# A change to a kernel

A Trainium2 kernel in raw Bass. Each change is traced through the code before it is run; then its result is given, and at the end why.

## The inputs

The reference program's inputs, by name, type and shape:

~~~text
x: float32 [32, 256, 384]
adj: bool [32, 256, 256]
L0_gnn_Wq: float32 [384, 384]
L0_gnn_bq: float32 [384]
L0_gnn_Wk: float32 [384, 384]
L0_gnn_bk: float32 [384]
L0_gnn_Wv: float32 [384, 384]
L0_gnn_bv: float32 [384]
L0_gnn_Wf: float32 [384, 384]
L0_gnn_bf: float32 [384]
L1_gnn_W: float32 [12, 384, 32]
L1_gnn_b: float32 [32]
L1_gnn_w_src: float32 [12, 32, 1]
L1_gnn_w_dst: float32 [12, 32, 1]
L1_gnn_H_w: float32 [384, 384]
L1_gnn_H_b: float32 [384]
~~~

## The kernel

This version passes the check below. Parts that the changes do not touch are left out, as marked.

~~~python
import concourse.bass as bass
from concourse import mybir
F32 = mybir.dt.float32
F32R = mybir.dt.float32r
BF16 = mybir.dt.bfloat16
U8 = mybir.dt.uint8
ALU = mybir.AluOpType
ACT = mybir.ActivationFunctionType
AX = mybir.AxisListType
P = 128
GRAPHS, NODES, H = 32, 256, 384
PAIRS = GRAPHS // 2
T = 2 * NODES // P
W = T * P
KC = H // P
NH, HD = 6, 64
AH, OD = 12, 32
E1 = OD + 1
UNITS = 2 * NH
SLOTS = 10
# ... lines 21 to 27 stand in the diff
SHIFT = 40.0
# ... lines 29 to 33 left out
        self.sem, self.per = nc.alloc_semaphore(name), per
    def upto(self, p, k):
        return p * self.per + k
def due(p, k):
    return not isinstance(p, int) or p > 0 or (p == 0 and k > 0)
class Chain:
    def __init__(self, nc, name):
        self.sem, self.per, self.count = nc.alloc_semaphore(name), None, 0
# ... lines 42 to 46 left out
    def link(self, eng, ins, p):
        self.count += 1
        ins.then_inc(self.sem, 1)
        eng.wait_ge(self.sem, (0 if isinstance(p, int) and p == 0 else p * self.per) + self.count)
def _banks():
    layer0 = [("A", c) for c in range(KC)] + PROJECTIONS + [("E", c) for c in range(KC)]
    for s in range(UNITS + 2):
        layer0 += [("S", s)] * (s < UNITS) + [("PT", s - 2)] * (s >= 2)
# ... lines 55 to 62 stand in the diff
    uses, totals = {}, []
    for lot in (layer0, layer1):
        last, count = {}, 0
# ... lines 66 to 75 left out
def graph_layers(nc, x, adj, adjT, Wq, Wk, Wv, Wf, W1, HwT, bq, bk, bv, bf, gb, w_src, w_dst, Hb, out):
# ... lines 77 to 82 left out
    w_names = ("Wq", "Wk", "Wv", "Wf", "W1", "Hw")
    w_dram = (Wq, Wk, Wv, Wf, W1, HwT)
    w_hi = {n: sb(n + "_hi", [P, KC, H], F32R) for n in w_names}
    w_lo = {n: sb(n + "_lo", [P, KC, H], F32R) for n in w_names}
    bf_b, Hb_b = sb("bf_b", [P, H]), sb("Hb_b", [P, H])
    wsrc_b, wdst_b, gb_b = sb("wsrc_b", [P, H]), sb("wdst_b", [P, H]), sb("gb_b", [P, OD])
    bq_c, bq8_c, bk_c, bv_c = sb("bq_c", [P, KC]), sb("bq8_c", [P, KC]), sb("bk_c", [P, KC]), sb("bv_c", [P, KC])
# ... lines 90 to 100 left out
    probs = sb("probs", [P, 4, 2, NODES])
    probsT = sb("probsT", [P, 2, 2, NODES])
    nmax, rsum, rinv = sb("nmax", [P, 4, 2]), sb("rsum", [P, 4, 2]), sb("rinv", [P, 4, 2])
# ... lines 104 to 107 left out
    hr, hy = sb("hr", [P, T, H]), sb("hy", [P, T, H])
    h1 = sb("h1", [P, T, AH, OD])
    gl = sb("gl", [P, T, H])
# ... lines 111 to 119 left out
    a_neg = sb("a_neg", [P, T, AH])
# ... lines 121 to 127 stand in the diff
    dinv = sb("dinv", [P, 2, NH])
    e_sb = sb("e_sb", [P, 2, H])
# ... lines 130 to 132 left out
    ctx = bank[3]
# ... lines 134 to 140 stand in the diff
    stat_done, rstd_done, ln1_done = sig("stat_done", 1), sig("rstd_done", 1), sig("ln1_done", T)
    xb_done, mask_done = sig("xb_done", 1), sig("mask_done", 1)
    hi_done, lo_done = sig("hi_done", KC), sig("lo_done", KC)
# ... lines 144 to 150 stand in the diff
    hr_done, hy_done = sig("hr_done", T), sig("hy_done", T)
    hi2_done, lo2_done = sig("hi2_done", KC), sig("lo2_done", KC)
    th_done, h1_done, gl_done, gate_done = sig("th_done", T), sig("h1_done", T), sig("gl_done", T), sig("gate_done", T)
# ... lines 154 to 160 left out
    e1_done, elu_done, w1_done, out_done, stored = (sig("e1_done", T), sig("elu_done", T), sig("w1_done", T),
# ... lines 162 to 164 left out
    chain_a2, chain_d2 = Chain(nc, "chain_a2"), Chain(nc, "chain_d2")
    def bank_of(name, k):
        return bank[USES[name, k][0]]
    def filled(name, k):
        return USES[name, k][1] + 1
# ... lines 170 to 176 left out
    def before(p, name, k):
        b, _, earlier = USES[name, k]
        if earlier[1:] == ("pair before",):
            what = ("acc", 0) if b in (6, 7) else earlier[0]
# ... lines 181 to 184 left out
    def used_before(p, name, k):
        signal, count, pair = before(p, name, k)
        return due(pair, count)
    def reader_done(p, name, k):
        signal, count, pair = before(p, name, k)
        return signal.sem, signal.upto(pair, count)
# ... lines 191 to 197 left out
    def sync_body(sp, pn, p0, p1, p2):
        if pn is not None:
            if due(pn - 1, 1):
                sp.wait_ge(ln1_done.sem, ln1_done.upto(pn - 1, T))
                settle(sp)
                sp.wait_ge(xb_done.sem, xb_done.upto(pn - 1, 1))
                settle(sp)
            sp.dma_start(x_sb[:, :, :], x_v[pn, :, :, :]).then_inc(x_in.sem, 16)
            if due(pn - 1, 1):
                sp.wait_ge(mask_done.sem, mask_done.upto(pn - 1, 1))
                settle(sp)
            sp.dma_start(adj_u[:, :, :], adj_v[pn, :, :, :]).then_inc(adj_in.sem, 16)
        if p2 is not None:
            for g in range(2):
# ... lines 212 to 218 stand in the diff
                settle(sp)
                sp.wait_ge(adjN_done.sem, adjN_done.upto(p0 - 1, 1))
                settle(sp)
            sp.dma_start(adjT_u[:, :, :], adjT_v[p0, :, :, :]).then_inc(adjT_in.sem, 16)
# ... lines 223 to 228 left out
    def project(o, name, t, c):
        return chunk_product(o[:, 0:H], c, hT_hi[:, c, seg(t)], hT_lo[:, c, seg(t)], w_hi[name][:, c, :], w_lo[name][:, c, :])
    def tensor_body(pe, p0, p1, p2):
        def s_rows(n, p):
            g, head = gat(n)
            if used_before(p, "SR", n):
                pe.wait_ge(*reader_done(p, "SR", n))
            o = bank_of("SR", n)
            for k in range(2):
                last = nc.tensor.matmul(o[:, k * NODES:(k + 1) * NODES], sel[:, head + k, :],
                                        sT[:, g * NODES:(g + 1) * NODES], start=True, stop=True)
            last.then_inc(use1.sem, 1)
        def gather(n, p):
            g, head = gat(n)
            first = head - head % NH
            if n == 0:
                pe.wait_ge(adjT_done.sem, adjT_done.upto(p, 1))
                pe.wait_ge(gl_done.sem, gl_done.upto(p, T))
                pe.wait_ge(h1_done.sem, h1_done.upto(p, T))
            elif n % 3 == 0:
                pe.wait_ge(acc_out.sem, acc_out.upto(p, 2 * (n // 3)))
            if n % 6 == 0:
                pe.wait_ge(x2_done.sem, x2_done.upto(p, 2 * g + 2))
            if n % 3 == 0:
                for i in range(2):
                    for j in range(2):
                        for part in range(3):
                            nc.tensor.matmul(acc[i][:, NH * E1:2 * NH * E1], adj_p[:, 2 * g + j, seg(i)],
                                             X[:, 2 * g + j, part, 1, first:first + NH, :],
                                             start=j == 0 and part == 0, stop=False, skip_group_check=True)
            pe.wait_ge(m_done.sem, m_done.upto(p, n + 1))
            for k in range(2):
                col = (head + k) % NH
                for i in range(2):
                    o = acc[i][:, 0:2 * NH * E1].rearrange("p (r h e) -> p r h e", r=2, h=NH)[:, :, col, :]
                    for j in range(2):
                        for part in range(3):
                            last = nc.tensor.matmul(o, Mp[:, n % 2, k, j, seg(i)], X[:, 2 * g + j, part, :, head + k, :],
                                                    start=False, stop=False, skip_group_check=True)
            last.then_inc(mm_done.sem, 1)
        def scores(n):
            c, g, side, head = unit(n)
            rows = slice(side * HD, (side + 1) * HD)
            if used_before(p0, "S", n):
                pe.wait_ge(*reader_done(p0, "S", n))
            o = bank_of("S", n)
            if n == 0:
                pe.wait_ge(q_done.sem, q_done.upto(p0, KC))
                pe.wait_ge(k_done.sem, k_done.upto(p0, KC))
# ... lines 278 to 284 left out
        def probs_T(n):
            if used_before(p0, "PT", n):
# ... lines 287 to 293 stand in the diff
            last.then_inc(use0.sem, 1)
        def context(n):
            c, g, side, head = unit(n)
            pe.wait_ge(pt_done.sem, pt_done.upto(p0, n + 1))
            if n == 0:
                pe.wait_ge(v_done.sem, v_done.upto(p0, T))
            if n == 0 and due(p0 - 1, KC):
                pe.wait_ge(clo_done.sem, clo_done.upto(p0 - 1, KC))
            if n % 4 == 0 and c > 0:
                pe.wait_ge(clo_done.sem, clo_done.upto(p0, c))
            for k in range(2):
                last = nc.tensor.matmul(ctx[side * HD:(side + 1) * HD, g * NODES:(g + 1) * NODES],
# ... lines 306 to 311 stand in the diff
                    pe.wait_ge(*reader_done(p0, "A", c))
                o = bank_of("A", c)
                for t in range(T):
                    if c == 0:
                        pe.wait_ge(ln1_done.sem, ln1_done.upto(p0, t + 1))
# ... lines 317 to 323 stand in the diff
            if p2 is not None and n + 1 < UNITS:
# ... lines 325 to 330 stand in the diff
                for c in range(KC):
                    if slot == 0:
# ... lines 333 to 341 left out
        if p1 is not None:
            for c in range(KC):
                if p0 is not None:
                    pe.wait_ge(*reader_done(p0, "E", c))
# ... lines 346 to 350 left out
                last.then_inc(e_filled.sem, 1)
# ... lines 352 to 370 stand in the diff
                settle(pe)
                o_b = bank_of("sT", 0)[:, :].bitcast(BF16)
                for t in range(T):
                    last = nc.tensor.transpose(o_b[0:3 * AH, seg(t)], s_parts[:, t, :], ident_b[:, :])
# ... lines 375 to 397 stand in the diff
                output(t, [KC - 1]).then_inc(use0.sem, 1)
            for t in range(3, T):
                pe.wait_ge(*reader_done(p0, "D", t))
                output(t, range(KC)).then_inc(use0.sem, 1)
    def vector_body(dve, pn, p0, p1, p2):
# ... lines 403 to 413 left out
        def neighbours(n, p):
            g, head = gat(n)
            dve.wait_ge(use1.sem, use1.upto(p, filled("SR", n)))
            if n >= 2:
                dve.wait_ge(mm_done.sem, mm_done.upto(p, n - 1))
            elif due(p - 1, UNITS):
                dve.wait_ge(mm_done.sem, mm_done.upto(p - 1, UNITS))
            o = bank_of("SR", n)
            for k in range(2):
                for j in range(2):
                    t = 2 * g + j
                    last = nc.vector.scalar_tensor_tensor(
                        Mp[:, n % 2, k, j, :], o[:, k * NODES:(k + 1) * NODES], d_neg[:, t, head + k:head + k + 1],
                        adj_n[:, t, :], ALU.is_ge, ALU.mult)
            last.then_inc(m_done.sem, 1)
        def acc_leave(q, p):
            g, hf = q // 2, q % 2
            heads = slice(hf * NH, (hf + 1) * NH)
            dve.wait_ge(mm_done.sem, mm_done.upto(p, 3 * q + 3))
            if q > 0:
                dve.wait_ge(f_done.sem, f_done.upto(p, 2 * q))
            elif due(p - 1, 2 * T):
                dve.wait_ge(f_done.sem, f_done.upto(p - 1, 2 * T))
            for i in range(2):
                t = 2 * g + i
                left, right = acc[i][:, 0:NH * E1], acc[i][:, NH * E1:2 * NH * E1]
                nc.vector.tensor_tensor(part1[:, i, :, :], left.rearrange("p (h e) -> p h e", h=NH),
                                        a_neg[:, t, heads].unsqueeze(2).broadcast_to([P, NH, E1]), ALU.mult)
                nc.vector.tensor_tensor(part2[:, i, :, :], right.rearrange("p (h e) -> p h e", h=NH),
                                        e_out[:, t, 1, heads].unsqueeze(2).broadcast_to([P, NH, E1]),
                                        ALU.mult).then_inc(acc_out.sem, 1)
        def divide(q, p, chain):
            g, hf = q // 2, q % 2
            heads = slice(hf * NH, (hf + 1) * NH)
            for i in range(2):
                dve.wait_ge(num_done.sem, num_done.upto(p, 2 * q + i + 1))
                last = nc.vector.reciprocal(dinv[:, i, :], part1[:, i, :, OD])
            chain.link(dve, last, p)
            for i in range(2):
                nc.vector.tensor_tensor(h1[:, 2 * g + i, heads, :], part1[:, i, :, 0:OD],
                                        dinv[:, i, :].unsqueeze(2).broadcast_to([P, NH, OD]),
                                        ALU.mult).then_inc(f_done.sem, 1)
        def elu(t):
            dve.wait_ge(e1_done.sem, e1_done.upto(p2, t + 1))
            v = h1[:, t, :, :].rearrange("p h e -> p (h e)")
            nc.vector.scalar_tensor_tensor(v, e_sb[:, t % 2, :], -1.0, v, ALU.add, ALU.max).then_inc(elu_done.sem, 1)
        def mix(tiles):
            for t in tiles:
                dve.wait_ge(w1_done.sem, w1_done.upto(p2, t + 1))
                dve.wait_ge(gate_done.sem, gate_done.upto(p2, t + 1))
                v = h1[:, t, :, :].rearrange("p h e -> p (h e)")
                last = nc.vector.scalar_tensor_tensor(v, gl[:, t, :], 1.0, v, ALU.add, ALU.mult)
# ... lines 466 to 472 stand in the diff
            nc.vector.scalar_tensor_tensor(cT_lo[:, c, :], ctx[:, :], bv_c[:, c:c + 1], cT_hi[:, c, :].bitcast(F32),
                                           ALU.add, ALU.subtract).then_inc(clo_done.sem, 1)
        if p0 is not None:
            for c in range(KC):
                dve.wait_ge(use0.sem, use0.upto(p0, filled("A", c)))
# ... lines 478 to 480 left out
                                               ALU.max, ALU.subtract).then_inc(lo_done.sem, 1)
# ... lines 482 to 489 stand in the diff
                dve.wait_ge(y_done.sem, y_done.upto(p1, T))
# ... lines 491 to 493 left out
                settle(dve)
# ... lines 495 to 505 stand in the diff
                if p0 is not None:
                    dve.wait_ge(use0.sem, use0.upto(p0, filled("A", KC - 1)))
                for t in range(T):
                    nc.vector.tensor_scalar(hn[:, t, :], y[:, t, :], mv2[:, t, 0:1], rstd2[:, t:t + 1],
# ... lines 510 to 517 stand in the diff
                o = bank_of("E", c)
# ... lines 519 to 543 stand in the diff
                nc.vector.tensor_reduce(sd[:, t, :], tw[:, t % 2, :, :], AX.X, ALU.add).then_inc(sd_done.sem, 1)
            if pn is not None and s == 0:
                dve.wait_ge(x_in.sem, x_in.upto(pn, 16))
# ... lines 547 to 553 left out
            if p1 is not None and s == 2:
                dve.wait_ge(adjT_in.sem, adjT_in.upto(p1, 16))
                nc.vector.tensor_scalar(adj_n[:, :, :], adjT_u[:, :, :], -1.0, None, ALU.mult).then_inc(adjN_done.sem, 1)
            if pn is not None and s == 3:
                dve.wait_ge(stat_done.sem, stat_done.upto(pn, 1))
# ... lines 559 to 567 left out
            if p1 is not None and s == 4:
# ... lines 569 to 576 left out
                nc.vector.tensor_scalar(d_neg[:, :, :], d_of, -1.0, None, ALU.mult).then_inc(dneg_done.sem, 1)
            if p1 is not None and s == 5:
# ... lines 579 to 584 left out
                nc.vector.scalar_tensor_tensor(e_in[:, :, 1, :], u_sb[:, :, :], LEAK, m_sb[:, :, :], ALU.mult, ALU.subtract)
                nc.vector.tensor_tensor(e_in[:, :, 2, :].rearrange(by_graph, c=2), d4, D4, ALU.subtract).then_inc(ein_done.sem, 1)
# ... lines 587 to 594 stand in the diff
                nc.vector.tensor_tensor(G[:, t % 2, 0, :, 0:OD], h1[:, t, :, :],
# ... lines 596 to 608 stand in the diff
                                        X[:, t, 0, :, :, :].rearrange(flat), ALU.subtract).then_inc(r_done.sem, 1)
            if p1 is not None and s == FIRST + 5:
# ... lines 611 to 617 stand in the diff
                    dve.wait_ge(xb_done.sem, xb_done.upto(p0, 1))
                if t == 0 and due(p0 - 1, T):
                    dve.wait_ge(hy_done.sem, hy_done.upto(p0 - 1, T))
                nc.vector.tensor_tensor(y[:, t, :], o[:, 0:H], xb[:, t, :], ALU.add).then_inc(y_done.sem, 1)
    def scalar_body(act, p0, p1, p2):
# ... lines 623 to 626 left out
        def context_high(c):
            act.wait_ge(pv_done.sem, pv_done.upto(p0, 4 * c + 4))
            nc.scalar.activation(cT_hi[:, c, :], ctx[:, :], ACT.Identity, bias=bv_c[:, c:c + 1]).then_inc(chi_done.sem, 1)
        if p0 is not None:
            for c in range(KC):
                act.wait_ge(use0.sem, use0.upto(p0, filled("A", c)))
                o = bank_of("A", c)
                nc.scalar.activation(hT_hi[:, c, :], o[:, :], ACT.Relu).then_inc(hi_done.sem, 1)
        for slot in range(SLOTS + 1):
            if p0 is not None and 0 <= slot - 1 < SLOTS:
                what, k = PROJECTIONS[slot - 1]
                act.wait_ge(use0.sem, use0.upto(p0, filled(what, k)))
                o = bank_of(what, k)
                if what == "Q":
                    nc.scalar.activation(qT[:, k, :], o[:, :], ACT.Identity, bias=bq8_c[:, k:k + 1],
                                         scale=float(HD) ** -0.5).then_inc(q_done.sem, 1)
                elif what == "K":
# ... lines 644 to 650 stand in the diff
                    if t >= 2:
                        act.wait_ge(elu_done.sem, elu_done.upto(p2, t - 1))
                    elif due(p2 - 1, T):
# ... lines 654 to 656 left out
                for t in tiles:
                    nc.scalar.activation(e_sb[:, t % 2, :], e_sb[:, t % 2, :], ACT.Exp, scale=-1.0).then_inc(e1_done.sem, 1)
        if p1 is not None:
            for c in range(KC):
                act.wait_ge(e_filled.sem, e_filled.upto(p1, c + 1))
# ... lines 662 to 673 stand in the diff
                if s >= 4:
                    act.wait_ge(use0.sem, use0.upto(p0, filled("PT", s - 4)))
                elif due(p0 - 1, 1):
                    act.wait_ge(use0.sem, use0.upto(p0 - 1, filled("PT", UNITS - 1)))
                for q in range(2):
# ... lines 679 to 686 stand in the diff
                if s == 0 and due(p1 - 1, T):
                    act.wait_ge(elu_done.sem, elu_done.upto(p1 - 1, T))
# ... lines 689 to 696 stand in the diff
                act.wait_ge(use0.sem, use0.upto(p0, filled("PT", n)))
                o = bank_of("PT", n)
                if n >= 2:
                    act.wait_ge(pv_done.sem, pv_done.upto(p0, n - 1))
                elif due(p0 - 1, UNITS):
# ... lines 702 to 715 stand in the diff
                act.wait_ge(adjT_in.sem, adjT_in.upto(p1, 16))
                if due(p1 - 1, UNITS):
                    act.wait_ge(mm_done.sem, mm_done.upto(p1 - 1, UNITS))
                nc.scalar.activation(adj_p[:, :, :], adjT_u[:, :, :], ACT.Copy).then_inc(adjT_done.sem, 1)
            if p1 is not None and s == 5:
                act.wait_ge(ein_done.sem, ein_done.upto(p1, 1))
# ... lines 722 to 739 stand in the diff
        if p0 is not None:
            context_high(KC - 1)
    def gpsimd_body(pool, pn, p0, p1, p2):
# ... lines 743 to 747 left out
        def sum_parts(q, p):
            for i in range(2):
                pool.wait_ge(acc_out.sem, acc_out.upto(p, 2 * q + i + 1))
                nc.gpsimd.tensor_tensor(part1[:, i, :, :].rearrange(flat), part1[:, i, :, :].rearrange(flat),
                                        part2[:, i, :, :].rearrange(flat), ALU.add).then_inc(num_done.sem, 1)
        def add_bias(g, p):
            for t in (2 * g, 2 * g + 1):
                pool.wait_ge(f_done.sem, f_done.upto(p, 4 * g + 2 + t % 2 + 1))
# ... lines 756 to 765 stand in the diff
                    pool.wait_ge(use0.sem, use0.upto(p0 - 1, filled("S", UNITS - 1)))
                settle(pool)
                nc.gpsimd.tensor_scalar(mask[:, :, :], adj_u[:, :, :], -MASKED, MASKED, ALU.mult, ALU.add).then_inc(mask_done.sem, 1)
            if p1 is not None and slot == 1:
                pool.wait_ge(stat2_done.sem, stat2_done.upto(p1, 1))
# ... lines 771 to 778 stand in the diff
            if p0 is not None and slot == 2:
                if due(p0 - 1, T):
# ... lines 781 to 785 left out
        for s in range(STEPS):
            if pn is not None and s == 1:
                pool.wait_ge(stat_done.sem, stat_done.upto(pn, 1))
# ... lines 789 to 791 left out
            if p1 is not None and s < T:
# ... lines 793 to 799 left out
                nc.gpsimd.tensor_tensor(tw[:, s % 2, AH:2 * AH, :].rearrange(flat), th_f,
                                        wdst_b[:, :], ALU.mult).then_inc(tw_done.sem, 1)
            if p1 is not None and s == 4:
# ... lines 803 to 828 stand in the diff
        @block.sync
# ... lines 830 to 844 stand in the diff
            with sp.Fori(3, PAIRS - 1) as i:
                sync_body(sp, i + 1, i, i - 1, i - 2)
            sync_body(sp, None, PAIRS - 1, PAIRS - 2, PAIRS - 3)
            sync_body(sp, None, None, PAIRS - 1, PAIRS - 2)
            sync_body(sp, None, None, None, PAIRS - 1)
            for g in range(2):
# ... lines 851 to 858 stand in the diff
            with pe.Fori(3, PAIRS) as i:
                tensor_body(pe, i, i - 1, i - 2)
            tensor_body(pe, None, PAIRS - 1, PAIRS - 2)
# ... lines 862 to 876 stand in the diff
            with dve.Fori(3, PAIRS - 1) as i:
                vector_body(dve, i + 1, i, i - 1, i - 2)
            vector_body(dve, None, PAIRS - 1, PAIRS - 2, PAIRS - 3)
            vector_body(dve, None, None, PAIRS - 1, PAIRS - 2)
            vector_body(dve, None, None, None, PAIRS - 1)
# ... lines 882 to 891 stand in the diff
# ... lines 892 to 896 left out
        def _(pool):
# ... lines 898 to 907 left out
            for j in range(3):
                nc.gpsimd.affine_select(out=sel[:, :, :], in_=sel[:, :, :], compare_op=ALU.not_equal, fill=1.0,
                                        base=-AH * j, pattern=[[-1, AH], [0, P]], channel_multiplier=1).then_inc(set_up, 1)
# ... lines 911 to 917 stand in the diff
# ... lines 918 to 948 left out
~~~

## The check

Each version is built for the chip and then run in the instruction-level simulator with its race detector on. The run must end, and the outputs must be finite and agree with the reference within bounds. A version can fail by a data race, a semaphore race, a deadlock, NaN or inf, wrong values, a read of memory that it has not written, or a refusal by the build. The simulator fills memory that was never written with NaN and refuses most reads of bytes that still belong to an earlier tile. The race detector takes semaphore waits and drains, with what follows from them, as order. Queue order serves between TensorE's matmuls and transposes, except in the row-tile case below; on another engine it does not order a compute instruction's write after an earlier compute instruction's read, whatever the distance. It also counts as data races, when nothing orders them, two engines on one PSUM bank and 32-partition quadrant, reads included; two matmuls from different row tiles of one tiling mode into one bank and quadrant; and two Pool instructions in which different Q7 cores both read or both write the same 16 partitions, the cores being counted from each operand's start partition. A wait on an engine's compute instruction covers its earlier compute instructions. Most reads of SBUF or PSUM bytes last written under another tensor's name are refused, padding included.

## Change 1, to the kernel above

~~~diff
--- before.py
+++ after.py
@@ -21,7 +21,9 @@
 PROJECTIONS = [("Q", c) for c in range(KC)] + [("K", c) for c in range(KC)] + [("V", t) for t in range(T)]
 STEPS = UNITS + 3
 FIRST = 9
-EARLY = 5
+EARLY = 6
+GATE = 3
+FACTORS = (6, 7, 9, 11)
 EPS = 1e-5
 MASKED = -9000000000000000.0
 LEAK = 0.2
@@ -55,8 +57,8 @@
     layer0 += [("D", t) for t in range(T)]
     layer0 = [(x, n % 3) for n, x in enumerate(layer0)]
     layer1 = []
-    for t in range(T):
-        layer1 += [("h", t), ("gate", t)]
+    for s in range(GATE + T):
+        layer1 += [("h", s)] * (s < T) + [("gate", s - GATE)] * (s >= GATE)
     layer1 += [("sT", 0)]
     layer1 = [(x, 4 + n % 4) for n, x in enumerate(layer1)]
     layer1 += [(("SR", n), 4 + (n + 1) % 2) for n in range(UNITS)]
@@ -121,7 +123,8 @@
     G = sb("G", [P, 2, 2, AH, E1])
     g_flat = G[:, :, :, :, :].rearrange("p s r h e -> p (s r h e)")
     tw = g_flat[:, 0:4 * H].rearrange("p (s h e) -> p s h e", s=2, e=OD)
-    stage = g_flat[:, 0:KC * H].rearrange("p (c n) -> p c n", c=KC)
+    stage = [y[:, 0:KC, :], hr[:, 0:KC, :], hy[:, 0:KC, :], gl[:, 0:KC, :], h1[:, 0:KC, :, :].rearrange("p c h e -> p c (h e)"),
+             g_flat[:, 0:KC * H].rearrange("p (c n) -> p c n", c=KC)]
     X = sb("X", [P, T, 3, 2, AH, E1], BF16)
     Mp = sb("Mp", [P, 2, 2, 2, NODES], BF16)
     part1, part2 = sb("part1", [P, 2, NH, E1]), sb("part2", [P, 2, NH, E1])
@@ -134,7 +137,8 @@
     acc = [bank[6], bank[7]]
     def sig(name, per):
         return Signal(nc, name, per)
-    w_in, w_hi_done, w_lo_done = sig("w_in", 0), sig("w_hi_done", 0), sig("w_lo_done", 0)
+    w_in = [sig("w_in_" + n, 0) for n in w_names]
+    w_hi_done, w_lo_done = sig("w_hi_done", 0), sig("w_lo_done", 0)
     rows_in, consts = sig("rows_in", 0), sig("consts", 0)
     x_in, adj_in, adjT_in = sig("x_in", 16), sig("adj_in", 16), sig("adjT_in", 16)
     use0, use1 = sig("use0", USES0), sig("use1", USES1)
@@ -144,7 +148,8 @@
     e_filled = sig("e_filled", KC)
     q_done, k_done, v_done = sig("q_done", KC), sig("k_done", KC), sig("v_done", T)
     max_done, exp_done, rinv_done = sig("max_done", UNITS), sig("exp_done", 2 * UNITS), sig("rinv_done", UNITS)
-    pn_done, pt_done, pv_done = sig("pn_done", 2 * UNITS), sig("pt_done", UNITS), sig("pv_done", UNITS)
+    pn0_done, pn1_done = sig("pn0_done", UNITS), sig("pn1_done", UNITS)
+    pt_done, pv_done = sig("pt_done", UNITS), sig("pv_done", UNITS)
     chi_done, clo_done, y_done = sig("chi_done", KC), sig("clo_done", KC), sig("y_done", T)
     adjT_done, adjN_done = sig("adjT_done", 1), sig("adjN_done", 1)
     stat2_done, rstd2_done, ln2_done = sig("stat2_done", 1), sig("rstd2_done", 1), sig("ln2_done", T)
@@ -212,7 +217,7 @@
                 sp.wait_ge(out_done.sem, out_done.upto(p2, 2 * g + 2))
                 settle(sp)
                 sp.dma_start(out_v[p2, :, 2 * g:2 * g + 2, :],
-                             h1[:, 2 * g:2 * g + 2, :, :].rearrange("p t h e -> p t (h e)")).then_inc(stored[g].sem, 16)
+                             hy[:, 2 * g:2 * g + 2, :]).then_inc(stored[g].sem, 16)
         if p0 is not None:
             if due(p0 - 1, 2):
                 sp.wait_ge(adjT_done.sem, adjT_done.upto(p0 - 1, 1))
@@ -287,7 +292,8 @@
                 pe.wait_ge(*reader_done(p0, "PT", n))
             o = bank_of("PT", n)
             for q in range(2):
-                pe.wait_ge(pn_done.sem, pn_done.upto(p0, 2 * n + q + 1))
+                pn = (pn0_done, pn1_done)[q]
+                pe.wait_ge(pn.sem, pn.upto(p0, n + 1))
                 for k in range(2):
                     last = nc.tensor.transpose(o[:, k * NODES + q * P:k * NODES + (q + 1) * P],
                                                probs[:, n % 4, q, seg(k)], ident[:, :])
@@ -306,6 +312,8 @@
                                         v_sb[:, 2 * g + k, head * HD:(head + 1) * HD], probsT[:, n % 2, k, :],
                                         start=k == 0, stop=k == 1)
             last.then_inc(pv_done.sem, 1)
+        if p2 is not None:
+            s_rows(EARLY + 1, p2)
         if p0 is not None:
             for c in range(KC):
                 if used_before(p0, "A", c):
@@ -317,7 +325,6 @@
                     last = nc.tensor.transpose(o[:, seg(t)], hn[:, t, seg(c)], ident[:, :])
                 last.then_inc(use0.sem, 1)
         if p2 is not None:
-            s_rows(EARLY + 1, p2)
             gather(EARLY, p2)
         for slot in range(SLOTS):
             n = EARLY + 1 + slot
@@ -325,6 +332,8 @@
                 s_rows(n + 1, p2)
             if p0 is not None:
                 what, k = PROJECTIONS[slot]
+                if isinstance(p0, int) and p0 == 0:
+                    pe.wait_ge(w_lo_done.sem, w_names.index("W" + what.lower()) + 1)
                 if used_before(p0, what, k):
                     pe.wait_ge(*reader_done(p0, what, k))
                 o = bank_of(what, k)
@@ -352,19 +361,19 @@
         for s in range(STEPS):
             if p0 is not None and s < UNITS:
                 scores(s)
-            if p1 is not None and s < T:
-                for what, name in (("h", "W1"), ("gate", "Hw")):
-                    if used_before(p1, what, s):
-                        pe.wait_ge(*reader_done(p1, what, s))
+            for what, name, t in (("h", "W1", s), ("gate", "Hw", s - GATE)):
+                if p1 is not None and 0 <= t < T:
+                    if used_before(p1, what, t):
+                        pe.wait_ge(*reader_done(p1, what, t))
                     for c in range(KC):
-                        if s == 0 and what == "h":
+                        if s == 0:
                             pe.wait_ge(hi2_done.sem, hi2_done.upto(p1, c + 1))
                             pe.wait_ge(lo2_done.sem, lo2_done.upto(p1, c + 1))
-                        last = project(bank_of(what, s), name, s, c)
+                        last = project(bank_of(what, t), name, t, c)
                     last.then_inc(use1.sem, 1)
             if p0 is not None and 0 <= s - 2 < UNITS:
                 probs_T(s - 2)
-            if p1 is not None and s == FIRST - 1:
+            if p1 is not None and s == FIRST - 2:
                 if used_before(p1, "sT", 0):
                     pe.wait_ge(*reader_done(p1, "sT", 0))
                 pe.wait_ge(parts_done.sem, parts_done.upto(p1, 1))
@@ -375,23 +384,30 @@
                 last.then_inc(use1.sem, 1)
             if p1 is not None and s == FIRST:
                 pe.wait_ge(sT_done.sem, sT_done.upto(p1, 1))
-            if p1 is not None and 0 <= s - FIRST <= EARLY:
+            if p1 is not None and 0 <= s - FIRST < EARLY:
                 s_rows(s - FIRST, p1)
             if p0 is not None and 0 <= s - 3 < UNITS:
                 context(s - 3)
-            if p1 is not None and 0 <= s - FIRST - 1 < EARLY:
+            if p1 is not None and 0 <= s - FIRST - 1 < EARLY - 1:
                 gather(s - FIRST - 1, p1)
+        def output(t, chunks):
+            for c in chunks:
+                last = project(bank_of("D", t), "Wf", t, c)
+            return last
+        if p1 is not None:
+            s_rows(EARLY, p1)
         if p0 is not None:
-            def output(t, chunks):
-                for c in chunks:
-                    last = project(bank_of("D", t), "Wf", t, c)
-                return last
+            if isinstance(p0, int) and p0 == 0:
+                pe.wait_ge(w_lo_done.sem, len(w_names))
             pe.wait_ge(chi_done.sem, chi_done.upto(p0, KC - 1))
             pe.wait_ge(clo_done.sem, clo_done.upto(p0, KC - 1))
             for t in range(3):
                 if used_before(p0, "D", t):
                     pe.wait_ge(*reader_done(p0, "D", t))
                 output(t, range(KC - 1))
+        if p1 is not None:
+            gather(EARLY - 1, p1)
+        if p0 is not None:
             pe.wait_ge(chi_done.sem, chi_done.upto(p0, KC))
             pe.wait_ge(clo_done.sem, clo_done.upto(p0, KC))
             for t in range(3):
@@ -466,7 +482,7 @@
             chain_d2.link(dve, last, p2)
             for t in tiles:
                 v = h1[:, t, :, :].rearrange("p h e -> p (h e)")
-                nc.vector.scalar_tensor_tensor(v, v, 0.5, hy[:, t, :], ALU.mult, ALU.add).then_inc(out_done.sem, 1)
+                nc.vector.scalar_tensor_tensor(hy[:, t, :], v, 0.5, hy[:, t, :], ALU.mult, ALU.add).then_inc(out_done.sem, 1)
         def context_low(c):
             dve.wait_ge(pv_done.sem, pv_done.upto(p0, 4 * c + 4))
             dve.wait_ge(chi_done.sem, chi_done.upto(p0, c + 1))
@@ -482,8 +498,8 @@
         if p2 is not None:
             neighbours(EARLY + 1, p2)
         for slot in range(SLOTS + 1):
-            if p2 is not None and slot in (0, 3, 6):
-                acc_leave(slot // 3 + 1, p2)
+            if p2 is not None and slot in (2, 5):
+                acc_leave(slot // 3 + 2, p2)
             if p2 is not None and EARLY + 2 + slot < UNITS:
                 neighbours(EARLY + 2 + slot, p2)
             if p1 is not None and slot == 0:
@@ -495,11 +511,11 @@
                 for t in range(T):
                     last = nc.vector.bn_aggr(mv2[:, t, :], stats2[:, t, :])
                 last.then_inc(stat2_done.sem, 1)
-            if p2 is not None and slot in (1, 4, 7):
-                divide((slot - 1) // 3 + 1, p2, chain_d2)
-            if p2 is not None and slot in (2, 8):
-                elu((slot - 2) // 3)
-                elu((slot - 2) // 3 + 1)
+            if p2 is not None and slot in (0, 3, 6):
+                divide(slot // 3 + 1, p2, chain_d2)
+            if p2 is not None and slot in (3, 9):
+                elu((slot - 3) // 3)
+                elu((slot - 3) // 3 + 1)
             if p1 is not None and slot == 3:
                 dve.wait_ge(stat2_done.sem, stat2_done.upto(p1, 1))
                 dve.wait_ge(rstd2_done.sem, rstd2_done.upto(p1, 1))
@@ -510,8 +526,6 @@
                                             ALU.subtract, ALU.mult).then_inc(ln2_done.sem, 1)
             if p2 is not None and slot == 5:
                 mix((0, 1))
-            if p2 is not None and slot == 10:
-                mix((2, 3))
         if p1 is not None:
             for c in range(KC):
                 dve.wait_ge(e_filled.sem, e_filled.upto(p1, c + 1))
@@ -519,25 +533,33 @@
                 dve.wait_ge(hi2_done.sem, hi2_done.upto(p1, c + 1))
                 nc.vector.scalar_tensor_tensor(hT_lo[:, c, :], o[:, :], 0.0, hT_hi[:, c, :].bitcast(F32),
                                                ALU.max, ALU.subtract).then_inc(lo2_done.sem, 1)
+        if p2 is not None:
+            mix((2, 3))
         for s in range(STEPS):
             if p0 is not None and 0 <= s - 1 < UNITS:
                 n = s - 1
                 dve.wait_ge(exp_done.sem, exp_done.upto(p0, 2 * n + 2))
                 nc.vector.reciprocal(rinv[:, n % 4, :], rsum[:, n % 4, :]).then_inc(rinv_done.sem, 1)
+            if p0 is not None and s in (7, 11):
+                context_low((s - 7) // 4)
             if p0 is not None and s < UNITS:
                 dve.wait_ge(use0.sem, use0.upto(p0, filled("S", s)))
                 o = bank_of("S", s)
                 nc.vector.tensor_reduce(nmax[:, s % 4, :], o[:, :].rearrange("p (q k) -> p q k", q=2),
                                         AX.X, ALU.max, negate=True).then_inc(max_done.sem, 1)
-            if p0 is not None and s in (7, 11):
-                context_low((s - 7) // 4)
+            if p0 is not None and 0 <= s - 1 < UNITS:
+                n = s - 1
+                dve.wait_ge(rinv_done.sem, rinv_done.upto(p0, n + 1))
+                nc.vector.tensor_scalar(probs[:, n % 4, 1, :], probs[:, n % 4, 1, :], rinv[:, n % 4, 1:2], None,
+                                        ALU.mult).then_inc(pn1_done.sem, 1)
             if p1 is not None and s == FIRST + 4:
                 dve.wait_ge(aneg_done.sem, aneg_done.upto(p1, 1))
                 acc_leave(0, p1)
-            if p1 is not None and s < T:
-                dve.wait_ge(use1.sem, use1.upto(p1, filled("gate", s)))
-                o = bank_of("gate", s)
-                nc.vector.tensor_tensor(gl[:, s, :], o[:, 0:H], Hb_b[:, :], ALU.add).then_inc(gl_done.sem, 1)
+            if p1 is not None and 0 <= s - GATE < T:
+                t = s - GATE
+                dve.wait_ge(use1.sem, use1.upto(p1, filled("gate", t)))
+                o = bank_of("gate", t)
+                nc.vector.tensor_tensor(gl[:, t, :], o[:, 0:H], Hb_b[:, :], ALU.add).then_inc(gl_done.sem, 1)
             if p1 is not None and 0 <= s - 1 < T:
                 t = s - 1
                 dve.wait_ge(tw_done.sem, tw_done.upto(p1, t + 1))
@@ -587,8 +609,8 @@
             if p1 is not None and s == 6:
                 dve.wait_ge(e_done.sem, e_done.upto(p1, 2))
                 nc.vector.tensor_scalar(a_neg[:, :, :], e_out[:, :, 0, :], -1.0, None, ALU.mult).then_inc(aneg_done.sem, 1)
-            if p1 is not None and 0 <= s - 6 < T:
-                t = s - 6
+            if p1 is not None and s in FACTORS:
+                t = FACTORS.index(s)
                 if t >= 2:
                     dve.wait_ge(x2_done.sem, x2_done.upto(p1, t - 1))
                 dve.wait_ge(h1_done.sem, h1_done.upto(p1, t + 1))
@@ -596,13 +618,13 @@
                                         e_out[:, t, 2, :].unsqueeze(2).broadcast_to([P, AH, OD]), ALU.mult)
                 nc.vector.tensor_copy(G[:, t % 2, 0, :, OD:E1], e_out[:, t, 2, :].unsqueeze(2))
                 nc.vector.tensor_copy(G[:, t % 2, 1, :, OD:E1], e_leak[:, t, :].unsqueeze(2)).then_inc(g1_done.sem, 1)
-            if p1 is not None and 0 <= s - FIRST <= EARLY:
+            if p1 is not None and 0 <= s - FIRST < EARLY:
                 if s == FIRST:
                     dve.wait_ge(dneg_done.sem, dneg_done.upto(p1, 1))
                     dve.wait_ge(adjN_done.sem, adjN_done.upto(p1, 1))
                 neighbours(s - FIRST, p1)
-            if p1 is not None and 0 <= s - 7 < T:
-                t = s - 7
+            if p1 is not None and s - 1 in FACTORS:
+                t = FACTORS.index(s - 1)
                 dve.wait_ge(x0_done.sem, x0_done.upto(p1, t + 1))
                 flat = "p r h e -> p (r h e)"
                 nc.vector.tensor_tensor(G[:, t % 2, :, :, :].rearrange(flat), G[:, t % 2, :, :, :].rearrange(flat),
@@ -611,7 +633,12 @@
                 divide(0, p1, chain_d1)
         if p0 is not None:
             context_low(KC - 1)
-            for t in range(T):
+        if p1 is not None:
+            acc_leave(1, p1)
+        for t in range(T):
+            if p1 is not None and t == 3:
+                neighbours(EARLY, p1)
+            if p0 is not None:
                 dve.wait_ge(use0.sem, use0.upto(p0, filled("D", t)))
                 o = bank_of("D", t)
                 if t == 0:
@@ -644,7 +671,7 @@
                     nc.scalar.activation(kT[:, k, :], o[:, :], ACT.Identity, bias=bk_c[:, k:k + 1]).then_inc(k_done.sem, 1)
                 else:
                     nc.scalar.activation(v_sb[:, k, :], o[:, 0:H], ACT.Copy).then_inc(v_done.sem, 1)
-            if p2 is not None and slot in (2, 8):
+            if p2 is not None and slot in (2, 7):
                 tiles = (0, 1) if slot == 2 else (2, 3)
                 for t in tiles:
                     act.wait_ge(v1_done.sem, v1_done.upto(p2, t + 1))
@@ -662,12 +689,13 @@
                 o = bank_of("E", c)
                 nc.scalar.activation(hT_hi[:, c, :], o[:, :], ACT.Relu).then_inc(hi2_done.sem, 1)
         for s in range(STEPS):
+            if p0 is not None and s in (7, 11):
+                context_high((s - 7) // 4)
             if p0 is not None and 0 <= s - 1 < UNITS:
                 n = s - 1
                 act.wait_ge(rinv_done.sem, rinv_done.upto(p0, n + 1))
-                for q in range(2):
-                    nc.scalar.activation(probs[:, n % 4, q, :], probs[:, n % 4, q, :], ACT.Copy,
-                                         scale=rinv[:, n % 4, q:q + 1]).then_inc(pn_done.sem, 1)
+                nc.scalar.activation(probs[:, n % 4, 0, :], probs[:, n % 4, 0, :], ACT.Copy,
+                                     scale=rinv[:, n % 4, 0:1]).then_inc(pn0_done.sem, 1)
             if p0 is not None and s < UNITS:
                 o = bank_of("S", s)
                 act.wait_ge(max_done.sem, max_done.upto(p0, s + 1))
@@ -679,8 +707,6 @@
                     nc.scalar.activation(probs[:, s % 4, q, :], o[:, q * NODES:(q + 1) * NODES], ACT.Exp,
                                          bias=nmax[:, s % 4, q:q + 1],
                                          accum_out=rsum[:, s % 4, q:q + 1]).then_inc(exp_done.sem, 1)
-            if p0 is not None and s in (7, 11):
-                context_high((s - 7) // 4)
             if p1 is not None and s < T:
                 act.wait_ge(use1.sem, use1.upto(p1, filled("h", s)))
                 o = bank_of("h", s)
@@ -689,8 +715,8 @@
                 if s >= 2:
                     act.wait_ge(tw_done.sem, tw_done.upto(p1, s - 1))
                 nc.scalar.activation(th[:, s % 2, :, :].rearrange(flat), o[:, 0:H], ACT.Tanh).then_inc(th_done.sem, 1)
-                if s % 2 == 0 and due(p1 - 1, 16):
-                    act.wait_ge(stored[s // 2].sem, stored[s // 2].upto(p1 - 1, 16))
+                if s == 0 and due(p1 - 1, T):
+                    act.wait_ge(out_done.sem, out_done.upto(p1 - 1, T))
                 nc.scalar.activation(h1[:, s, :, :].rearrange(flat), o[:, 0:H], ACT.Copy).then_inc(h1_done.sem, 1)
             if p0 is not None and 0 <= s - 2 < UNITS:
                 n = s - 2
@@ -702,14 +728,12 @@
                     act.wait_ge(pv_done.sem, pv_done.upto(p0 - 1, UNITS))
                 nc.scalar.activation(probsT[:, n % 2, :, :].rearrange("p k q -> p (k q)"), o[:, :], ACT.Copy).then_inc(pt_done.sem, 1)
             if p1 is not None and s < 2:
-                if s == 0 and due(p1 - 1, T):
-                    act.wait_ge(out_done.sem, out_done.upto(p1 - 1, T))
                 if s == 0:
                     act.wait_ge(ln2_done.sem, ln2_done.upto(p1, T))
                 for t in (2 * s, 2 * s + 1):
                     nc.scalar.activation(hr[:, t, :], hn[:, t, :], ACT.Relu).then_inc(hr_done.sem, 1)
-            if p1 is not None and 0 <= s - 1 < T:
-                t = s - 1
+            if p1 is not None and 0 <= s - GATE - 1 < T:
+                t = s - GATE - 1
                 act.wait_ge(gl_done.sem, gl_done.upto(p1, t + 1))
                 nc.scalar.activation(gl[:, t, :], gl[:, t, :], ACT.Tanh, scale=0.5).then_inc(gate_done.sem, 1)
             if p1 is not None and s == 4:
@@ -722,18 +746,18 @@
                 nc.scalar.activation(e_out[:, :, 0:2, :], e_in[:, :, 0:2, :], ACT.Exp)
                 nc.scalar.activation(e_out[:, :, 2, :], e_in[:, :, 2, :], ACT.Exp, bias=shift_c[:, :]).then_inc(e_done.sem, 1)
                 nc.scalar.activation(e_leak[:, :, :], e_in[:, :, 2, :], ACT.Exp, scale=LEAK, bias=shift_c[:, :]).then_inc(e_done.sem, 1)
-            if p1 is not None and 0 <= s - 7 < T:
-                t = s - 7
+            if p1 is not None and s - 1 in FACTORS:
+                t = FACTORS.index(s - 1)
                 act.wait_ge(r_done.sem, r_done.upto(p1, t + 1))
                 nc.scalar.activation(X[:, t, 1, :, :, :].rearrange(flat4), G[:, t % 2, :, :, :].rearrange(flat4),
                                      ACT.Copy).then_inc(x1_done.sem, 1)
-            if p1 is not None and 0 <= s - 6 < T:
-                t = s - 6
+            if p1 is not None and s in FACTORS:
+                t = FACTORS.index(s)
                 act.wait_ge(g1_done.sem, g1_done.upto(p1, t + 1))
                 act.wait_ge(g2_done.sem, g2_done.upto(p1, t + 1))
                 nc.scalar.activation(X[:, t, 0, :, :, :].rearrange(flat4), G[:, t % 2, :, :, :].rearrange(flat4),
                                      ACT.Copy).then_inc(x0_done.sem, 1)
-            if p1 is not None and s == FIRST - 1:
+            if p1 is not None and s == FIRST - 2:
                 act.wait_ge(use1.sem, use1.upto(p1, filled("sT", 0)))
                 o = bank_of("sT", 0)
                 nc.scalar.activation(sT[0:3 * AH, :], o[:, :].bitcast(BF16)[0:3 * AH, 0:W], ACT.Copy).then_inc(sT_done.sem, 1)
@@ -756,10 +780,10 @@
                 nc.gpsimd.tensor_tensor(h1[:, t, :, :], h1[:, t, :, :],
                                         gb_b[:, :].unsqueeze(1).broadcast_to([P, AH, OD]), ALU.add).then_inc(v1_done.sem, 1)
         for slot in range(SLOTS + 1):
-            if p2 is not None and slot in (0, 3, 6):
-                sum_parts(slot // 3 + 1, p2)
-            if p2 is not None and slot in (1, 7):
-                add_bias(slot // 7, p2)
+            if p2 is not None and slot in (2, 5):
+                sum_parts(slot // 3 + 2, p2)
+            if p2 is not None and slot in (0, 6):
+                add_bias(slot // 6, p2)
             if p0 is not None and slot == 0:
                 pool.wait_ge(adj_in.sem, adj_in.upto(p0, 16))
                 if due(p0 - 1, 1):
@@ -771,8 +795,8 @@
                 settle(pool)
                 chain_p1.link(pool, nc.gpsimd.tensor_scalar(veps2[:, :], mv2[:, :, 1], EPS, None, ALU.add), p1)
                 nc.gpsimd.tensor_tensor(rstd2[:, :], veps2[:, :], half[:, 0:T], ALU.pow).then_inc(rstd2_done.sem, 1)
-            if p2 is not None and slot in (3, 9):
-                for t in ((0, 1) if slot == 3 else (2, 3)):
+            if p2 is not None and slot in (4, 9):
+                for t in ((0, 1) if slot == 4 else (2, 3)):
                     pool.wait_ge(elu_done.sem, elu_done.upto(p2, t + 1))
                     v = h1[:, t, :, :].rearrange(flat)
                     nc.gpsimd.tensor_tensor(v, v, hr[:, t, :], ALU.subtract).then_inc(w1_done.sem, 1)
@@ -803,26 +827,31 @@
                 pool.wait_ge(dm_done.sem, dm_done.upto(p1, 1))
                 settle(pool)
                 nc.gpsimd.partition_all_reduce(dmax[:, :], dmax2[:, :], P, bass.bass_isa.ReduceOp.max).then_inc(dmax_done.sem, 1)
-            if p1 is not None and 0 <= s - 6 < T:
-                t = s - 6
+            if p1 is not None and s in FACTORS:
+                t = FACTORS.index(s)
                 pool.wait_ge(e_done.sem, e_done.upto(p1, 2))
                 pool.wait_ge(h1_done.sem, h1_done.upto(p1, t + 1))
                 if t >= 2:
                     pool.wait_ge(x2_done.sem, x2_done.upto(p1, t - 1))
                 nc.gpsimd.tensor_tensor(G[:, t % 2, 1, :, 0:OD], h1[:, t, :, :],
                                         e_leak[:, t, :].unsqueeze(2).broadcast_to([P, AH, OD]), ALU.mult).then_inc(g2_done.sem, 1)
-            if p1 is not None and 0 <= s - 7 < T:
-                t = s - 7
+            if p1 is not None and s - 1 in FACTORS:
+                t = FACTORS.index(s - 1)
                 f3 = "p r h e -> p (r h e)"
                 pool.wait_ge(x1_done.sem, x1_done.upto(p1, t + 1))
                 nc.gpsimd.tensor_tensor(X[:, t, 2, :, :, :].rearrange(f3), G[:, t % 2, :, :, :].rearrange(f3),
                                         X[:, t, 1, :, :, :].rearrange(f3), ALU.subtract).then_inc(x2_done.sem, 1)
-            if p1 is not None and s == 11:
+            if p1 is not None and s == FACTORS[-1] + 2:
                 pool.wait_ge(hr_done.sem, hr_done.upto(p1, T))
+                for g in range(2):
+                    if due(p1 - 1, 16):
+                        pool.wait_ge(stored[g].sem, stored[g].upto(p1 - 1, 16))
                 for t in range(T):
                     nc.gpsimd.tensor_tensor(hy[:, t, :], hr[:, t, :], y[:, t, :], ALU.add).then_inc(hy_done.sem, 1)
             if p1 is not None and s == FIRST + 4:
                 sum_parts(0, p1)
+        if p1 is not None:
+            sum_parts(1, p1)
     shift_c = sb("shift_c", [P, 1])
     block = nc.Block()
     with block:
@@ -830,15 +859,13 @@
         def _(sp):
             sp.dma_start(x_sb[:, :, :], x_v[0, :, :, :]).then_inc(x_in.sem, 16)
             sp.dma_start(adj_u[:, :, :], adj_v[0, :, :, :]).then_inc(adj_in.sem, 16)
-            for n, w in enumerate(w_dram):
-                if n:
-                    sp.wait_ge(w_hi_done.sem, n)
-                    sp.wait_ge(w_lo_done.sem, n)
-                sp.dma_start(stage, w.rearrange("(c p) n -> p c n", p=P)).then_inc(w_in.sem, 16)
+            sp.dma_start(stage[0], w_dram[0].rearrange("(c p) n -> p c n", p=P)).then_inc(w_in[0].sem, 16)
+            for col, dst in ((bq, bq_c), (bk, bk_c), (bv, bv_c)):
+                sp.dma_start(dst[:, :], col).then_inc(rows_in.sem, 16)
             for row, dst in ((bf, bf_b), (Hb, Hb_b), (w_src, wsrc_b), (w_dst, wdst_b), (gb, gb_b)):
                 sp.dma_start(dst[:, :], row.partition_broadcast(P).rearrange("p a n -> p (a n)")).then_inc(rows_in.sem, 16)
-            for col, dst in ((bq, bq_c), (bk, bk_c), (bv, bv_c)):
-                sp.dma_start(dst[:, :], col).then_inc(rows_in.sem, 16)
+            for n in range(1, len(w_names)):
+                sp.dma_start(stage[n], w_dram[n].rearrange("(c p) n -> p c n", p=P)).then_inc(w_in[n].sem, 16)
             sync_body(sp, 1, 0, None, None)
             sync_body(sp, 2, 1, 0, None)
             sync_body(sp, 3, 2, 1, 0)
@@ -851,8 +878,7 @@
                 sp.wait_ge(stored[g].sem, stored[g].upto(PAIRS, 0))
         @block.tensor
         def _(pe):
-            pe.wait_ge(consts.sem, 6)
-            pe.wait_ge(w_lo_done.sem, len(w_names))
+            pe.wait_ge(consts.sem, 3)
             tensor_body(pe, 0, None, None)
             tensor_body(pe, 1, 0, None)
             tensor_body(pe, 2, 1, 0)
@@ -862,15 +888,14 @@
             tensor_body(pe, None, None, PAIRS - 1)
         @block.vector
         def _(dve):
-            nc.vector.memset(shift_c[:, :], SHIFT).then_inc(consts.sem, 2)
-            dve.wait_ge(consts.sem, 2)
+            nc.vector.memset(shift_c[:, :], SHIFT).then_inc(consts.sem, 1)
+            vector_body(dve, 0, None, None, None)
             for n, name in enumerate(w_names):
                 dve.wait_ge(w_hi_done.sem, n + 1)
-                nc.vector.tensor_tensor(w_lo[name][:, :, :], stage, w_hi[name][:, :, :].bitcast(F32),
+                nc.vector.tensor_tensor(w_lo[name][:, :, :], stage[n], w_hi[name][:, :, :].bitcast(F32),
                                         ALU.subtract).then_inc(w_lo_done.sem, 1)
             dve.wait_ge(rows_in.sem, 16 * 8)
             nc.vector.tensor_scalar(bq8_c[:, :], bq_c[:, :], float(HD) ** -0.5, None, ALU.mult).then_inc(consts.sem, 1)
-            vector_body(dve, 0, None, None, None)
             vector_body(dve, 1, 0, None, None)
             vector_body(dve, 2, 1, 0, None)
             vector_body(dve, 3, 2, 1, 0)
@@ -882,10 +907,10 @@
         @block.scalar
         def _(act):
             for n, name in enumerate(w_names):
-                act.wait_ge(w_in.sem, 16 * (n + 1))
-                nc.scalar.activation(w_hi[name][:, :, :], stage, ACT.Copy).then_inc(w_hi_done.sem, 1)
+                act.wait_ge(w_in[n].sem, 16)
+                nc.scalar.activation(w_hi[name][:, :, :], stage[n], ACT.Copy).then_inc(w_hi_done.sem, 1)
             act.wait_ge(rows_in.sem, 16 * 8)
-            act.wait_ge(consts.sem, 6)
+            act.wait_ge(consts.sem, 3)
             scalar_body(act, 0, None, None)
             scalar_body(act, 1, 0, None)
             scalar_body(act, 2, 1, 0)
@@ -911,7 +936,6 @@
                 pool.wait_ge(set_up, 7 + j)
             pool.wait_ge(rows_in.sem, 16 * 8)
             pool.nop().then_inc(consts.sem, 1)
-            pool.nop().then_inc(consts.sem, 2)
             gpsimd_body(pool, 0, None, None, None)
             gpsimd_body(pool, 1, 0, None, None)
             gpsimd_body(pool, 2, 1, 0, None)
~~~

### Trace

1. The diff, hunk by hunk.
 - EARLY becomes 6; GATE=3 and FACTORS=(6,7,9,11) are new.
 - The layer1 bank list delays the gate uses.
 - `stage` becomes six views: y, hr, hy, gl, h1, g_flat. `w_in` splits into six semaphores.
 - `pn_done` splits into pn0 (ScalarE) and pn1 (VectorE).
 - The result is built in hy and stored from there; ScalarE's `stored` wait moves to Pool.
 - PE: s_rows, gather, gate, sT and weight waits move.
 - VectorE, ScalarE and Pool: acc_leave, divide, elu, mix, context and factor steps move.
 - Set-up: DMA order changes, `consts` totals 3, and `vector_body(0)` precedes the weight split.

2. Set-up counts. `consts` gets 1 from memset, 1 from bq8 and 1 from the Pool nop, so waits at 3 need all three. The nop's increment is no completion signal by the Trainium skill's PSUM page, but Pool first waits on `set_up` and on `rows_in` 128. `rows_in` still has 3+5=8 DMAs.

3. Does set-up lock? SP issues its set-up DMAs without waits. ScalarE's weight loop needs only `w_in[n]`>=16. `vector_body(0)` needs x_in and Pool's statistics; Pool waits only on rows_in before its body. Nothing there needs consts, so VectorE reaches the weight loop and bq8.

4. Staging bytes. Each weight has its own buffer of shape [P,3,384] (h1: 12*32=384) and its own semaphore. Who overwrites them? y is written after `use0` of D, and PE waits `w_lo_done` at 6 before D of pair 0. gl and h1 follow `use1`, which is later on PE. hr follows ln2_done, hy follows hr_done, and tw on G follows the h step. Every overwrite is behind the last w_lo. The definition line of y is left out, so its place before `stage` is not judged.

5. Weights on PE. Slots of pair 0 wait 1, 2, 3 for Wq, Wk, Wv; D waits 6; W1 and Hw come one body later. w_lo follows w_hi by VectorE's own wait.

6. Layer1 banks. The list is h0..h2, h3, gate0, gate1..gate3, sT, on banks 4,5,6,7,4,5,6,7,4; SR0 takes 5 and SR1 takes 4. PE issues h at s=0..3, gate at s=3..6 (h first at s=3), sT at s=7, SR from s=9: the list's order, so `filled` counts agree. gather(0) opens banks 6 and 7 after gl_done T and h1_done T, which cover gate2/3 and h2/h3.

7. Late gates against context. Gate t=3 reads hT at s=6. If cT shares hT (those lines are left out), context_high(0) would overwrite it at s=7. It waits pv_done 4, raised by context(3) at PE s=6, after gate3 in that pass. Ordered, with no pass to spare.

8. Normalising split. At step s VectorE takes exp_done 2n+2, writes rinv, later waits its own rinv_done n+1 and scales q=1; ScalarE scales q=0. PE waits both, each before the transposes of its q. Can exp(n+4) or rinv(n+4) overtake the VectorE read? exp(n+4) waits use0 of PT n, which needs pn1(n), and rinv(n+4) waits exp_done. The same-engine write after read is therefore ordered by semaphores.

9. Moved context at s=7. ScalarE needs context(3), from PE s=6; that needs probsT(3), copied at ScalarE s=5. VectorE's context_low(0) needs chi 1. PE context(4) at s=7 needs clo 1, which precedes nmax(7). No circle.

10. Units. Steps 9..14 run s_rows and neighbours 0..5, and steps 10..14 gathers 0..4. Afterwards PE does s_rows(6), three partial D groups, gather(5). gather(5) waits m_done 6, given at s=14. acc_leave(1) waits mm_done 6 and f_done 2 (divide(0), s=14). neighbours(6) at t=3 needs SR6 and mm_done 5. D waits on context chunks 0 and 1 there, not on acc_leave, so it does not close a loop.

11. Next body. s_rows(7) needs m_done 6. gather(6) needs acc_out 4 and x2_done 4. Slot 0: neighbours(8), divide(1). Slot 2: acc_leave(2) needs mm_done 9, from gather(8) at PE slot 1. PE slot 2's gather(9) needs acc_out 6. Slot 3: divide(2) and elu 0,1, whose exponentials come from ScalarE slot 2. Slot 5: acc_leave(3) needs mm_done 12, from PE slot 4. Slot 6: divide(3), then Pool add_bias(1); ScalarE slot 7; elu 2,3 at slot 9; mix(2,3) after E. All satisfiable.

12. Is dinv or part1 rewritten while VectorE still reads it? Each acc_leave(q) waits f_done 2q, covering the previous divide; part2's Pool read is covered through num_done.

13. Factors. G(2) at s=9 waits x2_done 1, Pool s=7; G(3) at s=11 waits x2_done 2, Pool s=8; r(3) and x2(3) run at s=12. Ring depth two is guarded. divide(2) overwrites h1 tiles 2,3 only after gather(6), which needed x2_done 4.

14. sT at PE s=7 waits parts_done, whose producer is left out. The printed s sums end at VectorE s=4, and nothing printed puts the producer behind s=7. sT_done at ScalarE s=7 precedes s=9.

15. Output in hy. mix writes hy in place, SP waits out_done and stores. Pool's next hy write waits both stored counts at 16 for p1-1. Does that lock? That store depends on mix(2,3), which runs before STEPS, while Pool waits at s=13. For the last pair mix has no hy_done wait, but w1_done is a later Pool instruction than the hy adds, and a wait covers earlier ones.

16. Removed waits. ScalarE's h1 copy no longer waits `stored`; the DMA no longer reads h1, and out_done T at s=0 covers mix. The hr write stands after that same wait. gl rewriting at s=3 follows mix's `chain_d2.link` wait, which covers VectorE's gl reads.

17. Weighing. No printed line leaves an access unordered or a wait unmet. The riskiest new access is the overwrite of hy by Pool while the store reads it, closed by `pool.wait_ge(stored[g].sem, stored[g].upto(p1 - 1, 16))`; next is late gate3 against context_high, closed by pv_done. The remaining doubt lies in the left-out lines for parts_done and y. The forecast is a pass.

Verdict before the run: it passes the check (chance of passing: 84 in 100).

### Result

The version passed the check.

## Why change 1 passed

A near version failed with a semaphore race:

~~~text
SemaphoreRace: Pool (I-6942) increments semaphore 109:consts from 3 to 5 and is not ordered after DVE (I-3778)'s wait for it >= 2, which can be met by DVE (I-3776) (incremented it to 2) and also by this update: on hardware the wait may pass after either.
~~~

From that version to this one:

~~~diff
--- before.py
+++ after.py
@@ -333,4 +333,6 @@
             if p0 is not None:
                 what, k = PROJECTIONS[slot]
+                if isinstance(p0, int) and p0 == 0:
+                    pe.wait_ge(w_lo_done.sem, w_names.index("W" + what.lower()) + 1)
                 if used_before(p0, what, k):
                     pe.wait_ge(*reader_done(p0, what, k))
@@ -396,4 +398,6 @@
             s_rows(EARLY, p1)
         if p0 is not None:
+            if isinstance(p0, int) and p0 == 0:
+                pe.wait_ge(w_lo_done.sem, len(w_names))
             pe.wait_ge(chi_done.sem, chi_done.upto(p0, KC - 1))
             pe.wait_ge(clo_done.sem, clo_done.upto(p0, KC - 1))
@@ -875,6 +879,5 @@
         @block.tensor
         def _(pe):
-            pe.wait_ge(consts.sem, 6)
-            pe.wait_ge(w_lo_done.sem, len(w_names))
+            pe.wait_ge(consts.sem, 3)
             tensor_body(pe, 0, None, None)
             tensor_body(pe, 1, 0, None)
@@ -886,6 +889,5 @@
         @block.vector
         def _(dve):
-            nc.vector.memset(shift_c[:, :], SHIFT).then_inc(consts.sem, 2)
-            dve.wait_ge(consts.sem, 2)
+            nc.vector.memset(shift_c[:, :], SHIFT).then_inc(consts.sem, 1)
             vector_body(dve, 0, None, None, None)
             for n, name in enumerate(w_names):
@@ -909,5 +911,5 @@
                 nc.scalar.activation(w_hi[name][:, :, :], stage[n], ACT.Copy).then_inc(w_hi_done.sem, 1)
             act.wait_ge(rows_in.sem, 16 * 8)
-            act.wait_ge(consts.sem, 6)
+            act.wait_ge(consts.sem, 3)
             scalar_body(act, 0, None, None)
             scalar_body(act, 1, 0, None)
@@ -935,5 +937,4 @@
             pool.wait_ge(rows_in.sem, 16 * 8)
             pool.nop().then_inc(consts.sem, 1)
-            pool.nop().then_inc(consts.sem, 2)
             gpsimd_body(pool, 0, None, None, None)
             gpsimd_body(pool, 1, 0, None, None)
~~~

The weakest place is the set-up semaphore `consts`. In the kernel before the change VectorE adds 2 and waits `dve.wait_ge(consts.sem, 2)`, while Pool's two nops add 1 and 2. Pool's 3 alone could meet that wait. It was safe because Pool first waits `rows_in` at 128, and SP issued the row DMAs only after `sp.wait_ge(w_lo_done.sem, n)`, whose increments VectorE makes after its `consts` wait.

The change drops those SP waits, so nothing orders Pool's increments behind VectorE's wait. The near version kept the wait at 2 and both nops. Its message names that pair: Pool's step "from 3 to 5" is not ordered after the wait for `>= 2`, which VectorE's own step to 2 can also meet.

Here the wait at 2 and the second nop are gone, the memset adds 1, and PE and ScalarE wait at 3. The total is 1 (memset) + 1 (nop) + 1 (`bq8_c`) = 3, so each wait needs every increment and no other set can meet it. `shift_c` is still covered, since ScalarE waits for all three.

The rule is that an increment which a wait did not count, and with which the wait could be met without one that it counted, must be ordered after that wait or after the increments it counted; the message shows one ordered after neither.

On a chip. No chip run of this version is shown, and a pass in the simulator leaves that open.

The trace in hindsight. Step 2 decided it: "waits at 3 need all three" is the line that shuts the race. It did not notice that the removed VectorE wait at 2 had lost its protection through SP's `w_lo_done` waits, and step 17 named the hy overwrite as the riskiest place instead.

Step 3 is false where it says "Pool waits only on rows_in before its body": Pool also waits `pool.wait_ge(set_up, 7 + j)`, as step 2 had it. The conclusion stands.

Steps 4, 7 and 14 leaned on left-out lines (the definition of y, whether cT shares hT, the producer of parts_done). The pass settles these doubts for the simulator.

To carry over. When a set-up change removes waits on one queue, check each semaphore with several incrementers for a wait below its total, and find which removed wait had kept the other increments behind it or behind the increments it counts.
